# A change to a kernel

A Trainium2 kernel in Tile. Each change is traced through the code before it is run; then its result is given, and at the end why.

## The inputs

From the reference program:

~~~python
kernel_name = 'mk_cond_resid_d2_seqx_r2_08221c'
_drawn_inputs = setup_inputs
def setup_inputs(seed: int=0):
    np.random.seed(seed)
    _w = jnp.asarray
    def _rec_inputs():
        import jax
        import jax.numpy as jnp
        _rk = jax.random.key(seed)
        x = -0.0003929 + 0.9999 * jax.random.normal(jax.random.fold_in(_rk, 1), (4, 1024, 1024), jnp.float32)
        _lenS = 1024 - jax.random.randint(jax.random.fold_in(_rk, 7), (4,), 0, max(1, 1024 // 4) + 1, jnp.int32)
        _lenS2 = 1024 - jax.random.randint(jax.random.fold_in(_rk, 8), (4,), 0, max(1, 1024 // 4) + 1, jnp.int32)
        cond_2048 = 0.00782532 + 1.00527 * jax.random.normal(jax.random.fold_in(_rk, 11), (4, 1024), jnp.float32)
        return (x, cond_2048)
    x, cond_2048 = _rec_inputs()
    def _L0_cond_setup():
        import jax, jax.numpy as jnp
        import numpy as np
        HEADS = 16
        EPS = 1e-06
        def _rms_norm(x, g):
            xf = x.astype(jnp.float32)
            y = xf * jax.lax.rsqrt(jnp.mean(xf * xf, axis=-1, keepdims=True) + EPS)
            return y.astype(x.dtype) * g
        key = jax.random.key(seed)
        ks = jax.random.split(key, 6)
        b, n, dim, emb_dim = (4, 1024, 1024, 1024)
        d_head = dim // HEADS
        return {'x': jax.random.normal(ks[0], (b, n, dim), jnp.float32), 'emb': jax.random.normal(ks[1], (b, 1, emb_dim), jnp.float32), 'W_emb': jax.random.normal(ks[2], (emb_dim, 2 * dim), jnp.float32) * emb_dim ** (-0.5), 'b_emb': jnp.zeros((2 * dim,), jnp.float32), 'g_norm': jnp.ones((dim,), jnp.float32), 'W_qkv': jax.random.normal(ks[3], (dim, 3 * dim), jnp.float32) * dim ** (-0.5), 'g_q': jnp.ones((d_head,), jnp.float32), 'g_k': jnp.ones((d_head,), jnp.float32), 'W_out': jax.random.normal(ks[4], (dim, dim), jnp.float32) * dim ** (-0.5)}
    _L0_cond_all = _L0_cond_setup()
    _L0_cond_in = {k: v for k, v in _L0_cond_all.items() if k in ('W_emb', 'b_emb', 'g_norm', 'W_qkv', 'g_q', 'g_k', 'W_out')}
    del _L0_cond_all
    def _L1_cond_setup():
        import jax, jax.numpy as jnp
        import numpy as np
        key = jax.random.key(seed)
        k1, k2, k3 = jax.random.split(key, 3)
        B, L, D, K = (4, 2048, 1024, 4)
        x = jax.random.normal(k1, (B, L, D), dtype=jnp.float32)
        w = jax.random.normal(k2, (K, 1, D), dtype=jnp.float32) * 0.1
        b = jax.random.normal(k3, (D,), dtype=jnp.float32) * 0.1
        return {'x': x, 'w': w, 'b': b}
    _L1_cond_all = _L1_cond_setup()
    _L1_cond_in = {k: v for k, v in _L1_cond_all.items() if k in ('b',)}
    del _L1_cond_all
    return {'x': x, 'cond_2048': cond_2048, 'L0_cond_W_emb': _L0_cond_in['W_emb'], 'L0_cond_b_emb': _L0_cond_in['b_emb'], 'L0_cond_g_norm': _L0_cond_in['g_norm'], 'L0_cond_W_qkv': _L0_cond_in['W_qkv'], 'L0_cond_g_q': _L0_cond_in['g_q'], 'L0_cond_g_k': _L0_cond_in['g_k'], 'L0_cond_W_out': _L0_cond_in['W_out'], 'L1_cond_b': _L1_cond_in['b']}
def setup_inputs(seed=0):
    import zlib
    import numpy as np
    out = dict(_drawn_inputs(seed))
    spreads = {'L0_cond_b_emb': (0.0, 0.1),
     'L0_cond_g_norm': (1.0, 0.578),
     'L0_cond_g_q': (1.0, 0.6),
     'L0_cond_g_k': (1.0, 0.6)}
    factors = {}
    for name, (base, spread) in spreads.items():
        noise = np.random.default_rng([zlib.crc32(name.encode()), seed]).standard_normal(out[name].shape)
        drawn = base * np.exp(spread * noise) if base else spread * noise
        out[name] = jnp.asarray(drawn.astype(out[name].dtype))
    for name, factor in factors.items():
        out[name] = (out[name] * factor).astype(out[name].dtype)
    return out
~~~

## The kernel

This version passes the check below.

~~~python
import math
from contextlib import ExitStack
from itertools import accumulate
import concourse.bass as bass
import concourse.tile as tile
from concourse import mybir
from concourse.masks import make_identity
from concourse._compat import with_exitstack
F32 = mybir.dt.float32
AF = mybir.ActivationFunctionType
ALU = mybir.AluOpType
AX = mybir.AxisListType
P = 128
HEADS = 16
EPS = 1e-06
@with_exitstack
def kernel_body(
    ctx: ExitStack,
    tc: tile.TileContext,
    x: bass.AP,
    cond: bass.AP,
    w_emb: bass.AP,
    b_emb: bass.AP,
    g_norm: bass.AP,
    w_qkv: bass.AP,
    g_q: bass.AP,
    g_k: bass.AP,
    w_out: bass.AP,
    conv_b: bass.AP,
    out: bass.AP,
):
    nc = tc.nc
    B, N, DIM = x.shape
    D = DIM // HEADS
    NJ = DIM // P
    NT = N // P
    HN = N // 2
    HT = NT // 2
    TAPS = cond.shape[0]
    PAD = TAPS - 1
    W3 = 3 * P
    KH = NJ // 2
    assert 2 * D == P and HN == 512 and B == TAPS
    const = ctx.enter_context(tc.tile_pool(name="const", bufs=1))
    wpool = ctx.enter_context(tc.tile_pool(name="wpool", bufs=1))
    apool = ctx.enter_context(tc.tile_pool(name="apool", bufs=1))
    small = ctx.enter_context(tc.tile_pool(name="small", bufs=2))
    ps_s = ctx.enter_context(tc.tile_pool(name="ps_s", bufs=2, space=bass.MemoryType.PSUM))
    ps_m = ctx.enter_context(tc.tile_pool(name="ps_m", bufs=2, space=bass.MemoryType.PSUM))
    ps_a = ctx.enter_context(tc.tile_pool(name="ps_a", bufs=1, space=bass.MemoryType.PSUM))
    ps_t = ctx.enter_context(tc.tile_pool(name="ps_t", bufs=1, space=bass.MemoryType.PSUM))
    ctx.enter_context(tc.manual_schedule(engines={mybir.EngineType.PE}))
    turn = [0]
    def evacuate(dst, src):
        turn[0] ^= 1
        if turn[0]:
            nc.scalar.copy(dst, src)
        else:
            nc.vector.tensor_copy(dst, src)
    ident = const.tile([P, P], F32, name="ident")
    make_identity(nc, ident)
    ones = const.tile([P, D], F32, name="ones")
    nc.vector.memset(ones, 1.0)
    R_COND, R_G, R_CB, R_BE = 0, TAPS * NJ, (TAPS + 1) * NJ, (TAPS + 2) * NJ
    R_GQ = R_BE + 2 * NJ
    NR = R_GQ + 2
    rows = const.tile([NR, P], F32, name="rows")
    nc.sync.dma_start(rows[R_COND:R_G, :], cond.rearrange("k (j p) -> (k j) p", p=P))
    nc.sync.dma_start(rows[R_G:R_CB, :], g_norm.rearrange("(j p) -> j p", p=P))
    nc.sync.dma_start(rows[R_CB:R_BE, :], conv_b.rearrange("(j p) -> j p", p=P))
    nc.sync.dma_start(rows[R_BE:R_GQ, :], b_emb.rearrange("(j p) -> j p", p=P))
    for i, g in enumerate((g_q, g_k)):
        for h in range(2):
            nc.sync.dma_start(rows[R_GQ + i : R_GQ + i + 1, h * D : (h + 1) * D], g.rearrange("(o d) -> o d", o=1))
    cols_ps = ps_t.tile([P, 512], F32, tag="t", name="cols_ps")
    nc.tensor.transpose(cols_ps[:, :NR], rows, ident[:NR, :NR])
    cols = const.tile([P, NR], F32, name="cols")
    nc.vector.tensor_copy(cols, cols_ps[:, :NR])
    condT = const.tile([P, NJ, B], F32, name="condT")
    nc.vector.tensor_copy(condT, cols[:, R_COND:R_G].rearrange("p (b j) -> p j b", j=NJ))
    gqk = const.tile([P, 1], F32, name="gqk")
    nc.vector.scalar_tensor_tensor(
        gqk,
        cols[:, R_GQ : R_GQ + 1],
        1.0 / math.sqrt(D),
        cols[:, R_GQ + 1 : R_GQ + 2],
        ALU.mult,
        ALU.mult,
    )
    tap_self = const.tile([P, NJ], F32, name="tap_self")
    nc.vector.tensor_scalar_add(tap_self, cols[:, R_COND + PAD * NJ : R_G], 1.0)
    halo = const.tile([P, NJ, PAD], F32, name="halo")
    mod_ps = ps_m.tile([P, 512], F32, tag="m", name="mod_ps")
    mod_ps = mod_ps[:, : 2 * NJ * B].rearrange("p (c b) -> p c b", b=B)
    for c in range(2 * NJ):
        we = apool.tile([P, NJ, P], F32, tag="sp", name=f"we_{c}", bufs=10)
        nc.sync.dma_start(we, w_emb[:, c * P : (c + 1) * P].rearrange("(k p) d -> p k d", p=P))
        for k in range(NJ):
            nc.tensor.matmul(
                mod_ps[:, c, :], we[:, k, :], condT[:, k, :], start=(k == 0), stop=(k == NJ - 1)
            )
    mod = const.tile([P, 2 * NJ, B], F32, name="mod")
    nc.vector.tensor_add(
        mod, mod_ps, cols[:, R_BE:R_GQ].unsqueeze(2).to_broadcast([P, 2 * NJ, B])
    )
    gain = const.tile([P, NJ, B], F32, name="gain")
    nc.vector.scalar_tensor_tensor(
        gain,
        mod[:, :NJ, :],
        1.0,
        cols[:, R_G:R_CB].unsqueeze(2).to_broadcast([P, NJ, B]),
        ALU.add,
        ALU.mult,
    )
    def rsqrt_(t):
        nc.scalar.activation(t, t, AF.Sqrt)
        nc.vector.reciprocal(t, t)
    class Quarter:
        def __init__(self, b, q, xnT):
            self.b, self.q, self.xnT = b, q, xnT
        def load(self):
            b, q = self.b, self.q
            ss = small.tile([P, 2, 2], F32, tag="ss", name=f"ss_{b}_{q}")
            rn = small.tile([P, 2], F32, tag="rn", name=f"rn_{b}_{q}")
            self.xt = {}
            for i in range(2):
                t0 = (2 * q + i) * P
                for g in range(2):
                    xt = apool.tile([P, HN], F32, tag="x", name=f"xt_{b}_{q}_{i}_{g}", bufs=9)
                    nc.sync.dma_start(xt, x[b, t0 : t0 + P, g * HN : (g + 1) * HN])
                    sq = apool.tile([P, HN], F32, tag="x", name=f"xsq_{b}_{q}_{i}_{g}", bufs=9)
                    nc.scalar.activation(sq, xt, AF.Square, accum_out=ss[:, i, g : g + 1])
                    self.xt[i, g] = xt
            nc.vector.tensor_add(rn, ss[:, :, 0], ss[:, :, 1])
            nc.vector.tensor_scalar(rn, rn, 1.0 / DIM, EPS, ALU.mult, ALU.add)
            rsqrt_(rn)
            for i in range(2):
                for g in range(2):
                    nc.vector.tensor_scalar_mul(self.xt[i, g], self.xt[i, g], rn[:, i : i + 1])
        def chunks(self, g):
            b, q = self.b, self.q
            tp = ps_s.tile([P, 4, 2 * P], F32, tag="s", name=f"xtp_{b}_{q}_{g}")
            for jj in range(4):
                for i in range(2):
                    nc.tensor.transpose(
                        tp[:, jj, i * P : (i + 1) * P], self.xt[i, g][:, jj * P : (jj + 1) * P], ident
                    )
            for jj in range(4):
                j = 4 * g + jj
                dst = self.xnT[:, j, q * 2 * P : (q + 1) * 2 * P]
                s, t = gain[:, j, b : b + 1], mod[:, NJ + j, b : b + 1]
                if jj // 2:
                    nc.scalar.activation(dst, tp[:, jj, :], AF.Identity, bias=t, scale=s)
                else:
                    nc.vector.tensor_scalar(dst, tp[:, jj, :], s, t, ALU.mult, ALU.add)
    class Pair:
        def __init__(self, b, c):
            self.b, self.c = b, c
            self.qk = {}
        def load(self):
            b, c = self.b, self.c
            self.w = []
            for kh in range(2):
                w = wpool.tile([P, KH, W3], F32, tag="w", name=f"w_{b}_{c}_{kh}", bufs=3)
                for s in range(3):
                    col = s * DIM + c * P
                    nc.sync.dma_start(
                        w[:, :, s * P : (s + 1) * P],
                        w_qkv[kh * HN : (kh + 1) * HN, col : col + P].rearrange("(k p) d -> p k d", p=P),
                    )
                self.w.append(w)
        def begin(self):
            b, c = self.b, self.c
            self.v = apool.tile([P, NT, P], F32, tag="v", name=f"v_{b}_{c}", bufs=3)
            self.qT = apool.tile([P, N], F32, tag="qT", name=f"qT_{b}_{c}", bufs=2)
            self.kT = apool.tile([P, N], F32, tag="kT", name=f"kT_{b}_{c}", bufs=2)
        def project(self, t, kh):
            b, c = self.b, self.c
            if kh == 0:
                self.pm = ps_m.tile([P, 512], F32, tag="m", name=f"pqkv_{b}_{c}_{t}")
            pm = self.pm
            for k in range(kh * KH, (kh + 1) * KH):
                nc.tensor.matmul(
                    pm[:, :W3],
                    xn[b][:, k, t * P : (t + 1) * P],
                    self.w[k // KH][:, k % KH, :],
                    start=(k == 0),
                    stop=(k == NJ - 1),
                )
            if kh == 0:
                return
            g = t // HT
            if t % HT == 0:
                self.qk[g] = apool.tile([P, HT, 2 * P], F32, tag="qk", name=f"qk_{b}_{c}_{g}", bufs=2)
            nc.scalar.copy(self.qk[g][:, t % HT, :], pm[:, : 2 * P])
            nc.vector.tensor_copy(self.v[:, t, :], pm[:, 2 * P : W3])
            if t % HT == HT - 1:
                self.normalize(g)
        def normalize(self, g):
            b, c = self.b, self.c
            qk = self.qk[g].rearrange("p t (h d) -> p (t h) d", d=D)
            ms = small.tile([P, 4 * HT], F32, tag="ms", name=f"ms_{b}_{c}_{g}")
            for i in range(2):
                sq = apool.tile([P, 2 * HT, D], F32, tag="x", name=f"sq_{b}_{c}_{g}_{i}", bufs=9)
                part = qk[:, 2 * HT * i : 2 * HT * (i + 1), :]
                nc.gpsimd.tensor_tensor(sq, part, part, ALU.mult)
                nc.vector.tensor_reduce(ms[:, 2 * HT * i : 2 * HT * (i + 1)], sq, AX.X, ALU.add)
            nc.vector.tensor_scalar(ms, ms, 1.0 / D, EPS, ALU.mult, ALU.add)
            rsqrt_(ms)
            nc.vector.tensor_mul(qk, qk, ms.unsqueeze(2).to_broadcast([P, 4 * HT, D]))
        def transposes(self, g):
            b, c = self.b, self.c
            cols_ = slice(g * HN, (g + 1) * HN)
            for s, dst in ((1, self.kT), (0, self.qT)):
                tp = ps_t.tile([P, 512], F32, tag="t", name=f"qkt_{b}_{c}_{g}_{s}")
                for i in range(HT):
                    nc.tensor.transpose(
                        tp[:, i * P : (i + 1) * P], self.qk[g][:, i, s * P : (s + 1) * P], ident
                    )
                if s:
                    nc.vector.tensor_scalar_mul(dst[:, cols_], tp, gqk)
                else:
                    nc.scalar.copy(dst[:, cols_], tp)
    class Unit:
        def __init__(self, pr, half):
            self.pr, self.half = pr, half
            self.name = f"{pr.b}_{pr.c}_{half}"
            self.sp = []
        def scores(self, kts):
            pr = self.pr
            for kt in kts:
                ps = ps_s.tile([P, 2, HN], F32, tag="s", name=f"s_{self.name}_{kt}")
                for h in range(2):
                    nc.tensor.matmul(
                        ps[:, h, :],
                        pr.kT[h * D : (h + 1) * D, kt * P : (kt + 1) * P],
                        pr.qT[h * D : (h + 1) * D, self.half * HN : (self.half + 1) * HN],
                        start=True,
                        stop=True,
                    )
                sp = apool.tile([P, 2, HN], F32, tag="sp", name=f"sp_{self.name}_{kt}", bufs=10)
                nc.scalar.copy(sp, ps)
                self.sp.append(sp)
                if kt == 1:
                    self.mx = apool.tile([P, 2, HN], F32, tag="mx", name=f"mx_{self.name}", bufs=1)
                if kt:
                    nc.vector.tensor_max(self.mx, self.mx if kt > 1 else self.sp[0], sp)
        def maximum(self):
            tp = ps_s.tile([P, 2 * HT, P], F32, tag="s", name=f"mxt_{self.name}")
            mx = self.mx.rearrange("p h (t q) -> p (h t) q", q=P)
            for i in range(2 * HT):
                nc.tensor.transpose(tp[:, i, :], mx[:, i, :], ident)
            self.m = small.tile([P, 2 * HT], F32, tag="m", name=f"m_{self.name}")
            nc.vector.tensor_reduce(self.m, tp, AX.X, ALU.max)
        def softmax(self):
            mb = ps_s.tile([P, 2 * HT, P], F32, tag="s", name=f"mb_{self.name}")
            for i in range(2 * HT):
                nc.tensor.transpose(mb[:, i, :], self.m[:, i : i + 1].to_broadcast([P, P]), ident)
            mb = mb.rearrange("p (h t) q -> p h (t q)", h=2)
            self.sum = apool.tile([P, 2, HN], F32, tag="sum", name=f"sum_{self.name}", bufs=1)
            for kt in range(NT):
                sp = self.sp[kt]
                nc.vector.tensor_sub(sp, sp, mb)
                nc.scalar.activation(sp, sp, AF.Exp)
                if kt:
                    nc.gpsimd.tensor_tensor(self.sum, self.sum if kt > 1 else self.sp[0], sp, ALU.add)
        def values(self, kts):
            if kts[0] == 0:
                self.pav = ps_a.tile([P, HN], F32, tag="a", name=f"pav_{self.name}")
            for kt in kts:
                for h in range(2):
                    nc.tensor.matmul(
                        self.pav[h * D : (h + 1) * D, :],
                        self.pr.v[:, kt, h * D : (h + 1) * D],
                        self.sp[kt][:, h, :],
                        start=(kt == 0),
                        stop=(kt == NT - 1),
                    )
        def finish(self):
            b, c = self.pr.b, self.pr.c
            tot = ps_t.tile([P, HN], F32, tag="t", name=f"tot_{self.name}")
            for h in range(2):
                nc.tensor.matmul(
                    tot[h * D : (h + 1) * D, :], ones, self.sum[:, h, :], start=True, stop=True
                )
            rec = apool.tile([P, HN], F32, tag="rec", name=f"rec_{self.name}", bufs=1)
            nc.vector.reciprocal(rec, tot)
            if self.half == 0:
                oTs[b, c] = apool.tile([P, N], F32, tag="oT", name=f"oT_{b}_{c}", bufs=9)
            nc.vector.tensor_mul(oTs[b, c][:, self.half * HN : (self.half + 1) * HN], self.pav, rec)
    class Out:
        def __init__(self, b, j, half):
            self.b, self.j, self.half = b, j, half
            self.name = f"{b}_{j}_{half}"
        def load(self):
            b, j, half = self.b, self.j, self.half
            js = slice(j * P, (j + 1) * P)
            self.w = []
            for kh in range(2):
                w = wpool.tile([P, KH, P], F32, tag="wo", name=f"wo_{self.name}_{kh}", bufs=3)
                nc.sync.dma_start(w, w_out[kh * HN : (kh + 1) * HN, js].rearrange("(k p) d -> p k d", p=P))
                self.w.append(w)
            d = self.w[j // KH][:, j % KH, :]
            nc.vector.tensor_add(d, d, ident)
            self.xc = apool.tile([P, HT, P], F32, tag="x", name=f"xc_{self.name}", bufs=9)
            nc.sync.dma_start(
                self.xc, x[b, half * HN : (half + 1) * HN, js].rearrange("(t p) d -> p t d", p=P)
            )
        def product(self, kh):
            b, j, half = self.b, self.j, self.half
            if kh == 0:
                self.pm = ps_m.tile([P, 512], F32, tag="m", name=f"po_{self.name}")
            for k in range(kh * KH, (kh + 1) * KH):
                nc.tensor.matmul(
                    self.pm,
                    self.w[kh][:, k % KH, :],
                    oTs[b, k][:, half * HN : (half + 1) * HN],
                    start=(k == 0),
                    stop=False,
                )
            if kh == 0:
                return
            for i in range(HT):
                nc.tensor.matmul(
                    self.pm[:, i * P : (i + 1) * P],
                    self.xc[:, i, :],
                    ident,
                    start=False,
                    stop=(i == HT - 1),
                )
            x1 = apool.tile([P, PAD + HN], F32, tag="x1", name=f"x1_{self.name}", bufs=2)
            if half:
                nc.vector.tensor_copy(x1[:, :PAD], halo[:, j, :])
            else:
                nc.vector.memset(x1[:, :PAD], 0.0)
            nc.scalar.copy(x1[:, PAD:], self.pm)
            self.y = apool.tile([P, HN], F32, tag="x", name=f"y_{self.name}", bufs=9)
            nc.scalar.activation(
                self.y,
                self.pm,
                AF.Identity,
                bias=cols[:, R_CB + j : R_CB + j + 1],
                scale=tap_self[:, j : j + 1],
            )
            for k in range(PAD - 1, -1, -1):
                r = R_COND + k * NJ + j
                nc.vector.scalar_tensor_tensor(
                    self.y, x1[:, k : k + HN], cols[:, r : r + 1], self.y, ALU.mult, ALU.add
                )
            if half == 0:
                nc.vector.tensor_copy(halo[:, j, :], x1[:, HN : HN + PAD])
        def store(self):
            b, j, half = self.b, self.j, self.half
            tp = ps_t.tile([P, 512], F32, tag="t", name=f"otp_{self.name}")
            for i in range(HT):
                nc.tensor.transpose(
                    tp[:, i * P : (i + 1) * P], self.y[:, i * P : (i + 1) * P], ident
                )
            ot = apool.tile([P, HT, P], F32, tag="x", name=f"ot_{self.name}", bufs=9)
            evacuate(ot.rearrange("p t d -> p (t d)"), tp)
            nc.gpsimd.dma_start(
                out[b, half * HN : (half + 1) * HN, j * P : (j + 1) * P].rearrange("(t p) d -> p t d", p=P), ot
            )
    SHARES = (0.06, 0.15, 0.06, 0.17, 0.16, 0.40)
    xn, oTs, pairs, quarters = {}, {}, {}, {}
    def outs(b, half, js):
        pieces, late = [], None
        for j in js:
            o = Out(b, j, half)
            pieces.append((0.0, o.load))
            pieces.append((3.5, lambda o=o: o.product(0)))
            if late is not None:
                pieces.append((0.4, late))
            pieces.append((3.9, lambda o=o: o.product(1)))
            late = o.store
        pieces.append((0.4, late))
        return pieces
    def start_batch(b):
        xn[b] = apool.tile([P, NJ, N], F32, tag="xnT", name=f"xnT_{b}", bufs=1)
        for q in range(4):
            quarters[b, q] = Quarter(b, q, xn[b])
    order = [(b, c) for b in range(B) for c in range(NJ)]
    def between(n, half):
        b, c = order[n]
        pieces = []
        if half == 0:
            pieces.append((0.0, lambda: pairs[b, c].transposes(1)))
        nxt = order[n + 1] if n + 1 < len(order) else None
        if nxt is not None:
            if half == 0:
                pr = pairs[nxt] = Pair(*nxt)
                pieces.append((0.0, pr.load))
                if nxt[1] == 0:
                    start_batch(nxt[0])
            pr = pairs[nxt]
            if nxt[1] == 0:
                for q in (2 * half, 2 * half + 1):
                    pieces.append((0.0, quarters[nxt[0], q].load))
                    for g in range(2):
                        pieces.append((0.9, lambda q=q, g=g: quarters[nxt[0], q].chunks(g)))
            if half == 0:
                pieces.append((0.0, pr.begin))
            else:
                pieces.append((0.9, lambda: pr.transposes(0)))
            pieces += [
                (2.6, lambda t=t, kh=kh: pr.project(t, kh))
                for t in range(half * HT, (half + 1) * HT)
                for kh in range(2)
            ]
        if b > 0 and 2 * c + half < 3:
            js = [(0, 0, 5), (0, 5, 8, 1, 0, 2), (1, 2, 8)][2 * c + half]
            for i in range(0, len(js), 3):
                pieces += outs(b - 1, js[i], range(js[i + 1], js[i + 2]))
        if nxt is None and half == 1:
            pieces += outs(b, 0, range(NJ))
        return pieces
    def cut(pieces, empty):
        ends = list(accumulate((0.0,) * empty + SHARES[empty:]))
        total = sum(t for t, _ in pieces)
        stretches, done = [[] for _ in SHARES], 0.0
        for t, piece in pieces:
            at = (done + t / 2) / max(total, 1e-9) * ends[-1]
            stretches[next((i for i, e in enumerate(ends) if at < e), len(ends) - 1)].append(piece)
            done += t
        return stretches
    start_batch(0)
    first = pairs[order[0]] = Pair(*order[0])
    first.load()
    first.begin()
    for q in range(4):
        quarters[0, q].load()
        for g in range(2):
            quarters[0, q].chunks(g)
        for t in (2 * q, 2 * q + 1):
            first.project(t, 0)
            first.project(t, 1)
    first.transposes(0)
    last = None
    for n in range(len(order)):
        for half in range(2):
            unit = Unit(pairs[order[n]], half)
            ends = n == len(order) - 1 and half == 1
            stretches = iter(cut(between(n, half), 2 if ends else 0))
            def fill():
                for piece in next(stretches):
                    piece()
            unit.scores((0, 1))
            if last is not None:
                last.values(range(0, HT))
            fill()
            unit.scores((2, 3))
            fill()
            unit.scores((4, 5))
            if last is not None:
                last.values(range(HT, NT))
                last.finish()
            fill()
            unit.scores((6, 7))
            fill()
            unit.maximum()
            fill()
            unit.softmax()
            fill()
            last = unit
    last.values(range(NT))
    last.finish()
    for _, piece in outs(B - 1, 1, range(NJ)):
        piece()
_INS = [
    "x",
    "cond_2048",
    "L0_cond_W_emb",
    "L0_cond_b_emb",
    "L0_cond_g_norm",
    "L0_cond_W_qkv",
    "L0_cond_g_q",
    "L0_cond_g_k",
    "L0_cond_W_out",
    "L1_cond_b",
]
_OUTS = [((4, 1024, 1024), "float32")]
def kernel(**inputs):
    import numpy as _np
    import concourse.bacc as _bacc
    import concourse.tile as _tile
    from concourse import mybir as _mybir
    from concourse.bass_utils import run_bass_kernel_spmd as _run
    nc = _bacc.Bacc("TRN2", target_bir_lowering=False, num_devices=1)
    arrays, args = {}, []
    for name in _INS:
        a = _np.ascontiguousarray(inputs[name])
        arrays[f"in_{name}_dram"] = a
        args.append(nc.dram_tensor(f"in_{name}_dram", a.shape, _mybir.dt.from_np(a.dtype), kind="ExternalInput").ap())
    for i, (shape, dtype) in enumerate(_OUTS):
        dt = _mybir.dt.from_np(_np.dtype(dtype))
        args.append(nc.dram_tensor(f"out_{i}_dram", shape, dt, kind="ExternalOutput").ap())
    with _tile.TileContext(nc) as tc:
        kernel_body(tc, *args)
    r = _run(nc, [arrays], core_ids=[0])
    return r.results[0]["out_0_dram"]
~~~

## The check

Each version is built for the chip and then run in the instruction-level simulator with its race detector on. The run must end, and the outputs must be finite and agree with the reference within bounds. A version can fail by a data race, a semaphore race, a deadlock, NaN or inf, wrong values, a read of memory that it has not written, or a refusal by the build. The simulator fills memory that was never written with NaN and refuses most reads of bytes that still belong to an earlier tile. Tile gives a tile its slot at its first write; tiles of one tag take their slots in the order in which the code first writes them, while other ready work may be reordered; a deadlock over slots is found when the kernel is built. The race detector takes semaphore waits and drains, with what follows from them, as order. Queue order serves between TensorE's matmuls and transposes, except in the row-tile case below; on another engine it does not order a compute instruction's write after an earlier compute instruction's read, whatever the distance. It also counts as data races, when nothing orders them, two engines on one PSUM bank and 32-partition quadrant, reads included; two matmuls from different row tiles of one tiling mode into one bank and quadrant; and two Pool instructions in which different Q7 cores both read or both write the same 16 partitions, the cores being counted from each operand's start partition. A wait on an engine's compute instruction covers its earlier compute instructions. Most reads of SBUF or PSUM bytes last written under another tensor's name are refused, padding included.

## Change 1, to the kernel above

~~~diff
--- before.py
+++ after.py
@@ -116,8 +116,8 @@
         nc.scalar.activation(t, t, AF.Sqrt)
         nc.vector.reciprocal(t, t)
     class Quarter:
-        def __init__(self, b, q, xnT):
-            self.b, self.q, self.xnT = b, q, xnT
+        def __init__(self, b, q):
+            self.b, self.q = b, q
         def load(self):
             b, q = self.b, self.q
             ss = small.tile([P, 2, 2], F32, tag="ss", name=f"ss_{b}_{q}")
@@ -126,9 +126,9 @@
             for i in range(2):
                 t0 = (2 * q + i) * P
                 for g in range(2):
-                    xt = apool.tile([P, HN], F32, tag="x", name=f"xt_{b}_{q}_{i}_{g}", bufs=9)
+                    xt = apool.tile([P, HN], F32, tag="x", name=f"xt_{b}_{q}_{i}_{g}", bufs=8)
                     nc.sync.dma_start(xt, x[b, t0 : t0 + P, g * HN : (g + 1) * HN])
-                    sq = apool.tile([P, HN], F32, tag="x", name=f"xsq_{b}_{q}_{i}_{g}", bufs=9)
+                    sq = apool.tile([P, HN], F32, tag="junk", name=f"xsq_{b}_{q}_{i}_{g}", bufs=1)
                     nc.scalar.activation(sq, xt, AF.Square, accum_out=ss[:, i, g : g + 1])
                     self.xt[i, g] = xt
             nc.vector.tensor_add(rn, ss[:, :, 0], ss[:, :, 1])
@@ -145,9 +145,11 @@
                     nc.tensor.transpose(
                         tp[:, jj, i * P : (i + 1) * P], self.xt[i, g][:, jj * P : (jj + 1) * P], ident
                     )
+            if g == 0:
+                self.xnT = apool.tile([P, NJ, 2 * P], F32, tag="xnT", name=f"xnT_{b}_{q}", bufs=4)
             for jj in range(4):
                 j = 4 * g + jj
-                dst = self.xnT[:, j, q * 2 * P : (q + 1) * 2 * P]
+                dst = self.xnT[:, j, :]
                 s, t = gain[:, j, b : b + 1], mod[:, NJ + j, b : b + 1]
                 if jj // 2:
                     nc.scalar.activation(dst, tp[:, jj, :], AF.Identity, bias=t, scale=s)
@@ -172,8 +174,7 @@
         def begin(self):
             b, c = self.b, self.c
             self.v = apool.tile([P, NT, P], F32, tag="v", name=f"v_{b}_{c}", bufs=3)
-            self.qT = apool.tile([P, N], F32, tag="qT", name=f"qT_{b}_{c}", bufs=2)
-            self.kT = apool.tile([P, N], F32, tag="kT", name=f"kT_{b}_{c}", bufs=2)
+            self.qT, self.kT = {}, {}
         def project(self, t, kh):
             b, c = self.b, self.c
             if kh == 0:
@@ -182,7 +183,7 @@
             for k in range(kh * KH, (kh + 1) * KH):
                 nc.tensor.matmul(
                     pm[:, :W3],
-                    xn[b][:, k, t * P : (t + 1) * P],
+                    quarters[b, t // 2].xnT[:, k, t % 2 * P : (t % 2 + 1) * P],
                     self.w[k // KH][:, k % KH, :],
                     start=(k == 0),
                     stop=(k == NJ - 1),
@@ -201,26 +202,26 @@
             qk = self.qk[g].rearrange("p t (h d) -> p (t h) d", d=D)
             ms = small.tile([P, 4 * HT], F32, tag="ms", name=f"ms_{b}_{c}_{g}")
             for i in range(2):
-                sq = apool.tile([P, 2 * HT, D], F32, tag="x", name=f"sq_{b}_{c}_{g}_{i}", bufs=9)
-                part = qk[:, 2 * HT * i : 2 * HT * (i + 1), :]
-                nc.gpsimd.tensor_tensor(sq, part, part, ALU.mult)
+                sq = apool.tile([P, 2 * HT, D], F32, tag="x", name=f"sq_{b}_{c}_{g}_{i}", bufs=8)
+                nc.scalar.activation(sq, qk[:, 2 * HT * i : 2 * HT * (i + 1), :], AF.Square)
                 nc.vector.tensor_reduce(ms[:, 2 * HT * i : 2 * HT * (i + 1)], sq, AX.X, ALU.add)
             nc.vector.tensor_scalar(ms, ms, 1.0 / D, EPS, ALU.mult, ALU.add)
             rsqrt_(ms)
             nc.vector.tensor_mul(qk, qk, ms.unsqueeze(2).to_broadcast([P, 4 * HT, D]))
-        def transposes(self, g):
+        def transposes(self, g, s):
             b, c = self.b, self.c
-            cols_ = slice(g * HN, (g + 1) * HN)
-            for s, dst in ((1, self.kT), (0, self.qT)):
-                tp = ps_t.tile([P, 512], F32, tag="t", name=f"qkt_{b}_{c}_{g}_{s}")
-                for i in range(HT):
-                    nc.tensor.transpose(
-                        tp[:, i * P : (i + 1) * P], self.qk[g][:, i, s * P : (s + 1) * P], ident
-                    )
-                if s:
-                    nc.vector.tensor_scalar_mul(dst[:, cols_], tp, gqk)
-                else:
-                    nc.scalar.copy(dst[:, cols_], tp)
+            tp = ps_t.tile([P, HN], F32, tag="t", name=f"qkt_{b}_{c}_{g}_{s}")
+            for i in range(HT):
+                nc.tensor.transpose(
+                    tp[:, i * P : (i + 1) * P], self.qk[g][:, i, s * P : (s + 1) * P], ident
+                )
+            tag = ("qT", "kT")[s]
+            dst = apool.tile([P, HN], F32, tag=tag, name=f"{tag}_{b}_{c}_{g}", bufs=3)
+            if s:
+                nc.vector.tensor_scalar_mul(dst, tp, gqk)
+            else:
+                nc.scalar.copy(dst, tp)
+            (self.qT, self.kT)[s][g] = dst
     class Unit:
         def __init__(self, pr, half):
             self.pr, self.half = pr, half
@@ -233,8 +234,8 @@
                 for h in range(2):
                     nc.tensor.matmul(
                         ps[:, h, :],
-                        pr.kT[h * D : (h + 1) * D, kt * P : (kt + 1) * P],
-                        pr.qT[h * D : (h + 1) * D, self.half * HN : (self.half + 1) * HN],
+                        pr.kT[kt // HT][h * D : (h + 1) * D, kt % HT * P : (kt % HT + 1) * P],
+                        pr.qT[self.half][h * D : (h + 1) * D, :],
                         start=True,
                         stop=True,
                     )
@@ -285,9 +286,9 @@
                 )
             rec = apool.tile([P, HN], F32, tag="rec", name=f"rec_{self.name}", bufs=1)
             nc.vector.reciprocal(rec, tot)
-            if self.half == 0:
-                oTs[b, c] = apool.tile([P, N], F32, tag="oT", name=f"oT_{b}_{c}", bufs=9)
-            nc.vector.tensor_mul(oTs[b, c][:, self.half * HN : (self.half + 1) * HN], self.pav, rec)
+            oT = apool.tile([P, HN], F32, tag="oT", name=f"oT_{self.name}", bufs=22)
+            nc.vector.tensor_mul(oT, self.pav, rec)
+            oTs[b, c, self.half] = oT
     class Out:
         def __init__(self, b, j, half):
             self.b, self.j, self.half = b, j, half
@@ -302,7 +303,7 @@
                 self.w.append(w)
             d = self.w[j // KH][:, j % KH, :]
             nc.vector.tensor_add(d, d, ident)
-            self.xc = apool.tile([P, HT, P], F32, tag="x", name=f"xc_{self.name}", bufs=9)
+            self.xc = apool.tile([P, HT, P], F32, tag="x", name=f"xc_{self.name}", bufs=8)
             nc.sync.dma_start(
                 self.xc, x[b, half * HN : (half + 1) * HN, js].rearrange("(t p) d -> p t d", p=P)
             )
@@ -314,7 +315,7 @@
                 nc.tensor.matmul(
                     self.pm,
                     self.w[kh][:, k % KH, :],
-                    oTs[b, k][:, half * HN : (half + 1) * HN],
+                    oTs[b, k, half],
                     start=(k == 0),
                     stop=False,
                 )
@@ -328,13 +329,13 @@
                     start=False,
                     stop=(i == HT - 1),
                 )
-            x1 = apool.tile([P, PAD + HN], F32, tag="x1", name=f"x1_{self.name}", bufs=2)
+            x1 = apool.tile([P, PAD + HN], F32, tag="x1", name=f"x1_{self.name}", bufs=1)
             if half:
                 nc.vector.tensor_copy(x1[:, :PAD], halo[:, j, :])
             else:
                 nc.vector.memset(x1[:, :PAD], 0.0)
             nc.scalar.copy(x1[:, PAD:], self.pm)
-            self.y = apool.tile([P, HN], F32, tag="x", name=f"y_{self.name}", bufs=9)
+            self.y = apool.tile([P, HN], F32, tag="x", name=f"y_{self.name}", bufs=8)
             nc.scalar.activation(
                 self.y,
                 self.pm,
@@ -356,64 +357,85 @@
                 nc.tensor.transpose(
                     tp[:, i * P : (i + 1) * P], self.y[:, i * P : (i + 1) * P], ident
                 )
-            ot = apool.tile([P, HT, P], F32, tag="x", name=f"ot_{self.name}", bufs=9)
+            ot = apool.tile([P, HT, P], F32, tag="x", name=f"ot_{self.name}", bufs=8)
             evacuate(ot.rearrange("p t d -> p (t d)"), tp)
             nc.gpsimd.dma_start(
                 out[b, half * HN : (half + 1) * HN, j * P : (j + 1) * P].rearrange("(t p) d -> p t d", p=P), ot
             )
     SHARES = (0.06, 0.15, 0.06, 0.17, 0.16, 0.40)
-    xn, oTs, pairs, quarters = {}, {}, {}, {}
-    def outs(b, half, js):
-        pieces, late = [], None
-        for j in js:
-            o = Out(b, j, half)
-            pieces.append((0.0, o.load))
-            pieces.append((3.5, lambda o=o: o.product(0)))
-            if late is not None:
-                pieces.append((0.4, late))
-            pieces.append((3.9, lambda o=o: o.product(1)))
-            late = o.store
-        pieces.append((0.4, late))
+    LEAD = 2
+    quarters, pairs, oTs, outs = {}, {}, {}, {}
+    NB = 2 * NJ
+    NTILES = B * NJ * NT
+    def ahead(T):
+        n, t = divmod(T, NT)
+        b, c = divmod(n, NJ)
+        pieces = []
+        if t == 0:
+            pairs[b, c] = Pair(b, c)
+            pieces.append((0.0, pairs[b, c].load))
+        if c == 0 and t % 2 == 0:
+            quarters[b, t // 2] = Quarter(b, t // 2)
+            pieces.append((0.0, quarters[b, t // 2].load))
         return pieces
-    def start_batch(b):
-        xn[b] = apool.tile([P, NJ, N], F32, tag="xnT", name=f"xnT_{b}", bufs=1)
-        for q in range(4):
-            quarters[b, q] = Quarter(b, q, xn[b])
-    order = [(b, c) for b in range(B) for c in range(NJ)]
-    def between(n, half):
-        b, c = order[n]
+    def tile(T):
+        n, t = divmod(T, NT)
+        b, c = divmod(n, NJ)
+        pr = pairs[b, c]
         pieces = []
-        if half == 0:
-            pieces.append((0.0, lambda: pairs[b, c].transposes(1)))
-        nxt = order[n + 1] if n + 1 < len(order) else None
-        if nxt is not None:
-            if half == 0:
-                pr = pairs[nxt] = Pair(*nxt)
-                pieces.append((0.0, pr.load))
-                if nxt[1] == 0:
-                    start_batch(nxt[0])
-            pr = pairs[nxt]
-            if nxt[1] == 0:
-                for q in (2 * half, 2 * half + 1):
-                    pieces.append((0.0, quarters[nxt[0], q].load))
-                    for g in range(2):
-                        pieces.append((0.9, lambda q=q, g=g: quarters[nxt[0], q].chunks(g)))
-            if half == 0:
-                pieces.append((0.0, pr.begin))
+        if t == 0:
+            pieces.append((0.0, pr.begin))
+        if c == 0 and t % 2 == 0:
+            for g in range(2):
+                pieces.append((0.9, lambda g=g: quarters[b, t // 2].chunks(g)))
+        for kh in range(2):
+            pieces.append((2.6, lambda kh=kh: pr.project(t, kh)))
+        return pieces
+    def after(T):
+        T -= LEAD
+        n, t = divmod(T, NT)
+        if T < 0 or t % HT != HT - 1:
+            return []
+        pr = pairs[divmod(n, NJ)]
+        return [(0.45, lambda s=s: pr.transposes(t // HT, s)) for s in (1, 0)]
+    def out_pieces(b, i):
+        o = outs[b, i] = Out(b, i % NJ, i // NJ)
+        return [(0.0, o.load), (3.5, lambda: o.product(0)), (3.9, lambda: o.product(1))]
+    def merge(a, b):
+        out, ta, tb = [], sum(t for t, _ in a) or 1.0, sum(t for t, _ in b) or 1.0
+        a, b, da, db = list(a), list(b), 0.0, 0.0
+        while a or b:
+            if not b or (a and da / ta <= db / tb):
+                da += a[0][0]
+                out.append(a.pop(0))
             else:
-                pieces.append((0.9, lambda: pr.transposes(0)))
-            pieces += [
-                (2.6, lambda t=t, kh=kh: pr.project(t, kh))
-                for t in range(half * HT, (half + 1) * HT)
-                for kh in range(2)
-            ]
-        if b > 0 and 2 * c + half < 3:
-            js = [(0, 0, 5), (0, 5, 8, 1, 0, 2), (1, 2, 8)][2 * c + half]
-            for i in range(0, len(js), 3):
-                pieces += outs(b - 1, js[i], range(js[i + 1], js[i + 2]))
-        if nxt is None and half == 1:
-            pieces += outs(b, 0, range(NJ))
-        return pieces
+                db += b[0][0]
+                out.append(b.pop(0))
+        return out
+    AHEAD = 3
+    plan = [2, 1, 1, 1, 1, 1, 1, 1, 1, 1, 1, 1, 1, 1, 1, 0]
+    last_plan = [2, 1, 1, 1, 1, 1, 1, 1, 1, 1, 0, 1, 0, 1, 3, 0]
+    assert sum(plan) == NB and sum(last_plan) == NB and len(plan) == NB
+    def between(p):
+        b, i = divmod(p, NB)
+        stream, other = [], []
+        for T in range(4 * p + NT + LEAD, 4 * p + NT + LEAD + 4):
+            if T + AHEAD < NTILES:
+                stream += ahead(T + AHEAD)
+            if T < NTILES:
+                stream += tile(T)
+            if T < NTILES + LEAD:
+                stream += after(T)
+        if b:
+            pl = last_plan if b == B - 1 else plan
+            late = None
+            for k in range(sum(pl[:i]), sum(pl[: i + 1])):
+                other += out_pieces(b - 1, k)
+                if late is not None:
+                    other.append((0.45, late))
+                late = outs[b - 1, k].store
+            other += [(0.0, lambda: None), (0.45, late)] if late is not None else []
+        return merge(stream, other)
     def cut(pieces, empty):
         ends = list(accumulate((0.0,) * empty + SHARES[empty:]))
         total = sum(t for t, _ in pieces)
@@ -423,49 +445,60 @@
             stretches[next((i for i, e in enumerate(ends) if at < e), len(ends) - 1)].append(piece)
             done += t
         return stretches
-    start_batch(0)
-    first = pairs[order[0]] = Pair(*order[0])
-    first.load()
-    first.begin()
-    for q in range(4):
-        quarters[0, q].load()
-        for g in range(2):
-            quarters[0, q].chunks(g)
-        for t in (2 * q, 2 * q + 1):
-            first.project(t, 0)
-            first.project(t, 1)
-    first.transposes(0)
+    def run(pieces):
+        for _, piece in pieces:
+            piece()
+    run(ahead(0) + ahead(2))
+    for T in range(NT + LEAD):
+        if T >= 1:
+            run(ahead(T + AHEAD))
+        run(tile(T))
+        run(after(T))
     last = None
-    for n in range(len(order)):
-        for half in range(2):
-            unit = Unit(pairs[order[n]], half)
-            ends = n == len(order) - 1 and half == 1
-            stretches = iter(cut(between(n, half), 2 if ends else 0))
-            def fill():
-                for piece in next(stretches):
-                    piece()
-            unit.scores((0, 1))
-            if last is not None:
-                last.values(range(0, HT))
-            fill()
-            unit.scores((2, 3))
-            fill()
-            unit.scores((4, 5))
-            if last is not None:
-                last.values(range(HT, NT))
-                last.finish()
-            fill()
-            unit.scores((6, 7))
-            fill()
-            unit.maximum()
-            fill()
-            unit.softmax()
-            fill()
-            last = unit
+    for p in range(B * NB):
+        unit = Unit(pairs[divmod(p // 2, NJ)], p % 2)
+        ends = p == B * NB - 1
+        if ends:
+            pieces, late = [], None
+            for k in range(NJ):
+                pieces += out_pieces(B - 1, k)
+                if late is not None:
+                    pieces.append((0.45, late))
+                late = outs[B - 1, k].store
+            pieces.append((0.45, late))
+        else:
+            pieces = between(p)
+        stretches = iter(cut(pieces, 2 if ends else 0))
+        def fill():
+            for piece in next(stretches):
+                piece()
+        unit.scores((0, 1))
+        if last is not None:
+            last.values(range(0, HT))
+        fill()
+        unit.scores((2, 3))
+        fill()
+        unit.scores((4, 5))
+        if last is not None:
+            last.values(range(HT, NT))
+            last.finish()
+        fill()
+        unit.scores((6, 7))
+        fill()
+        unit.maximum()
+        fill()
+        unit.softmax()
+        fill()
+        last = unit
     last.values(range(NT))
     last.finish()
-    for _, piece in outs(B - 1, 1, range(NJ)):
-        piece()
+    late = None
+    for k in range(NJ, NB):
+        run(out_pieces(B - 1, k))
+        if late is not None:
+            late()
+        late = outs[B - 1, k].store
+    late()
 _INS = [
     "x",
     "cond_2048",
~~~

### Trace

1. Hunks in order.
- `Quarter`: loses its shared `xnT`. `xt` stays on tag "x" with bufs 9→8, and the square scratch moves to tag "junk" (bufs=1).
- `chunks`: a per-quarter `xnT` [128,8,256], bufs=4.
- `begin`: `qT`/`kT` become dicts.
- `project`: reads `quarters[b, t // 2].xnT`.
- `normalize`: squares on ScalarE instead of GpSimd, scratch on tag "x".
- `transposes(g, s)`: one [128,512] tile per half, tags qT/kT, bufs=3.
- `scores`: indexes by half.
- `finish`: `oT` per half, bufs=22.
- `Out`: `xc`, `y`, `ot` on "x" with bufs=8; `x1` bufs=1.
- Driver: rewritten around tile numbers T with LEAD=2, AHEAD=3, `plan` and `merge`.

2. Space, in bytes per partition.
- apool: sp 40960, x 16384, junk 2048, xnT 32768, v 12288, qT 6144, kT 6144, qk 8192, mx 4096, sum 4096, rec 2048, oT 45056, x1 2060, in all 182284.
- wpool: 18432+6144=24576.
- const is about 2240 and small about 320, padding included.
- The total is about 209420 against about 208 KiB, so it fits with some 3.4 KB left. PSUM is still 4+2+1+1 = 8 banks.

3. Do the indices reach the right data? Prologue T=0..9: `tile(0..9)` projects pair 0 fully and t=0,1 of pair 1. `after(5)` and `after(9)` transpose halves 0 and 1 of pair 0. Unit 0 therefore has kT[0], kT[1] and qT[0]. `between(p)` covers T=4p+10..4p+13. At p=1, T=17 gives T-LEAD=15, t=7, so pair 1's half 1 is ready for unit 2. At p=61, T=257 gives 255, the last pair. The indices hold.

4. kT with 3 slots: pair n+1 half 1 takes the slot of pair n half 0. That half is last read by `unit.scores((2, 3))` of unit 2n+1, and the transposes sit at the end of that unit's pieces, after those scores on the PE. qT half 0 is last read in unit 2n. qk with 2 slots: half 0 is read by `after(5)` before tile 8 rewrites it. xnT: quarter 0 of batch 1 is written at T=64, and its slot was last read at T=57. All of these orders are sound.

5. New operands: `nc.scalar.activation(sq, ..., AF.Square)` reads and writes SBUF on ScalarE, which is legal. The local `def tile(T)` hides only the module name, and the annotation was evaluated earlier. In `merge`, `out` is local to that function. The row tiles of `scores` write separate banks (`ps[:, h, :]` is 2 KiB each), as before.

6. "w" has 3 slots, and pair n+1 is loaded at T=8n+5, before pair n's last projection at 8n+7. Its second tile waits for `self.w[0]` of pair n. Projections do not depend on that DMA, and wo loads are another tag, which may be scheduled ahead. No cycle arises from this tag.

7. Tag "x", 8 slots, first written in code order: who holds slots around a batch change? `ahead(T + AHEAD)` loads quarter q at T=2q-3 (relative to the batch), and its `chunks` run at T=2q. When quarter q is loaded, quarter q-1 is still unconsumed. Two quarters are 2×4 = 8 tiles, the whole tag.

8. Batch 0→1 in p=13 (b=0): no outs are merged. At T=63 quarter 1 is loaded and `normalize` needs two "x" slots. They come from quarter 0's chunks at T=64. Between these the PE has nothing that depends on `sq`, since the transposes come at T=65. This passes, with no spare slot.

9. Batch 1→2, p=29: `divmod(29, 16)` gives b=1, i=13, and `plan[13]` = 1, so one Out of batch 0 is merged. T=126..129.
Stream weights: project(126) ×2; load of quarter 1 (ahead(130)); project(127) ×2 with `normalize`; `begin`; `chunks(0)` and `chunks(1)` of quarter 0 (0.9 each); project(128) ×2; load of quarter 2 (`ahead(132)`: t=4, c=0); project(129) ×2; then `after(129)`, where T-LEAD=127, t=7: two transposes of 0.45. The total is 20.8+1.8+0.9=23.5.
Other: load 0, product(0) 3.5, product(1) 3.9, no-op 0, store 0.45; total 7.85.

10. Running `merge`: project(126,0) (0.11); Out load and product(0) (0.446); project(126,1), quarter 1's load, project(127,0), project(127,1) (0.4426, still ≤0.446), `begin`, `chunks(0)` (0.481); product(1) (0.943); `chunks(1)`, project(128) ×2, quarter 2's load, project(129,0) (0.851), project(129,1) (22.6/23.5=0.962). Now 0.962 > 0.943, so the no-op and the store come next, and only then the two `transposes`. `cut` keeps this order.

11. The "x" order is thus: xc, quarter 1 ×4, sq ×2, y, quarter 2 ×4, ot. Early part: quarter 0 (4) + xc + quarter 1 (4) is 9, so the last tile of quarter 1 waits for `chunks(0)` on the PE. That depends on nothing later. sq, sq and y follow as `chunks(0)`, product(1) and `chunks(1)` release slots. Progress continues.

12. At the store: quarter 1 holds 4. Quarter 2 takes 4, the last of them once y is released by the store's transposes. That is 8 of 8. `ot` is next in the tag and needs a ninth slot. The first of these eight to be released are quarter 1's, read by `nc.tensor.transpose(... self.xt[i, g] ...)` in tile(130), which belongs to p=30.

13. Can the PE reach tile(130)? After the store's four transposes into `tp = ps_t.tile([P, 512], F32, tag="t", name=f"otp_...")`, that bank is released only by `evacuate(ot..., tp)`, which needs the `ot` slot. The next stream piece on the PE is `pr.transposes(t // HT, s)` for pair 15, whose `tp` has the same tag "t" in `ps_t`, bufs=1. It waits for the evacuation. The PE is under `manual_schedule`, so tile(130)'s chunks cannot move ahead of it. Cycle: PE transposes → ps_t slot → `ot` evacuation → "x" slot → quarter 1's chunks → PE behind those transposes.

14. Could `ot` overtake quarter 2? Tag order forbids it, since the quarter 2 load is written earlier in the code. Could y or sq supply the slot? sq's slots and y's are already counted as quarter 2's. The square scratch is on "junk" and neither helps nor hurts. p=45 (b=2, i=13) repeats the same pattern.

15. Weighing: addresses, values, space and engine legality close. The slot cycle at p=29 rests on `bufs=8` with two quarters prefetched, and on the single `ps_t` bank under a fixed PE order. It does not depend on timing. The forecast is a deadlock over slots found at the build.

Verdict before the run: it deadlocks (chance of passing: 7 in 100).

### Result

The version deadlocked.

~~~text
DeadlockException: Deadlock detected!
Tile w_2_1_1_7495 (needed by I-7496, InstDMACopy from kernel.py::169) is waiting for a slot of tag 'w' of pool 'wpool' (bufs=3); all of that tag's slots are held by w_2_0_0_6853, w_2_0_1_6857, w_2_1_0_7491.
Tile wo_1_0_0_1_7786 (needed by I-7787, InstDMACopy from kernel.py::302) is waiting for a slot of tag 'wo' of pool 'wpool' (bufs=3); all of that tag's slots are held by wo_0_7_1_0_7257, wo_0_7_1_1_7259, wo_1_0_0_0_7784.
Tile x1_1_0_0_7849 (needed by I-7850, InstMemset from kernel.py::336) is waiting for a slot of tag 'x1' of pool 'apool' (bufs=1); all of that tag's slots are held by x1_0_7_1_7411.
Tile qkt_1_7_1_1_7208 (needed by I-7209, InstMatmult from kernel.py::215) is waiting for a slot of tag 't' of pool 'ps_t' (bufs=1); all of that tag's slots are held by otp_0_6_1_7200.
Tile ot_0_6_1_7205 (needed by I-7206, InstTensorCopy from kernel.py::57) is waiting for a slot of tag 'x' of pool 'apool' (bufs=8); all of that tag's slots are held by xt_2_1_0_0_7017, xt_2_1_0_1_7021, xt_2_1_1_0_7025, xt_2_1_1_1_7029, xt_2_2_0_0_7165, xt_2_2_0_1_7169, xt_2_2_1_0_7173, xt_2_2_1_1_7177.
If the tiles on a line above must be live at the same time, raise bufs= for their tag or give some of them another tag.
  line 530, in kernel: with _tile.TileContext(nc) as tc:
~~~

## Trying a fix

Steps 11 to 13 found it: `ot_0_6_1` needs a ninth slot of tag "x" while quarters 1 and 2 of batch 2 (`xt_2_1_*`, `xt_2_2_*`) hold all 8; `qkt_1_7_1_1` waits behind `otp_0_6_1`. The tag must supply nine slots, and space permits it.

~~~diff
--- before.py
+++ after.py
@@ -127,5 +127,5 @@
                 t0 = (2 * q + i) * P
                 for g in range(2):
-                    xt = apool.tile([P, HN], F32, tag="x", name=f"xt_{b}_{q}_{i}_{g}", bufs=8)
+                    xt = apool.tile([P, HN], F32, tag="x", name=f"xt_{b}_{q}_{i}_{g}", bufs=9)
                     nc.sync.dma_start(xt, x[b, t0 : t0 + P, g * HN : (g + 1) * HN])
                     sq = apool.tile([P, HN], F32, tag="junk", name=f"xsq_{b}_{q}_{i}_{g}", bufs=1)
@@ -203,5 +203,5 @@
             ms = small.tile([P, 4 * HT], F32, tag="ms", name=f"ms_{b}_{c}_{g}")
             for i in range(2):
-                sq = apool.tile([P, 2 * HT, D], F32, tag="x", name=f"sq_{b}_{c}_{g}_{i}", bufs=8)
+                sq = apool.tile([P, 2 * HT, D], F32, tag="x", name=f"sq_{b}_{c}_{g}_{i}", bufs=9)
                 nc.scalar.activation(sq, qk[:, 2 * HT * i : 2 * HT * (i + 1), :], AF.Square)
                 nc.vector.tensor_reduce(ms[:, 2 * HT * i : 2 * HT * (i + 1)], sq, AX.X, ALU.add)
@@ -304,5 +304,5 @@
             d = self.w[j // KH][:, j % KH, :]
             nc.vector.tensor_add(d, d, ident)
-            self.xc = apool.tile([P, HT, P], F32, tag="x", name=f"xc_{self.name}", bufs=8)
+            self.xc = apool.tile([P, HT, P], F32, tag="x", name=f"xc_{self.name}", bufs=9)
             nc.sync.dma_start(
                 self.xc, x[b, half * HN : (half + 1) * HN, js].rearrange("(t p) d -> p t d", p=P)
@@ -336,5 +336,5 @@
                 nc.vector.memset(x1[:, :PAD], 0.0)
             nc.scalar.copy(x1[:, PAD:], self.pm)
-            self.y = apool.tile([P, HN], F32, tag="x", name=f"y_{self.name}", bufs=8)
+            self.y = apool.tile([P, HN], F32, tag="x", name=f"y_{self.name}", bufs=9)
             nc.scalar.activation(
                 self.y,
@@ -358,5 +358,5 @@
                     tp[:, i * P : (i + 1) * P], self.y[:, i * P : (i + 1) * P], ident
                 )
-            ot = apool.tile([P, HT, P], F32, tag="x", name=f"ot_{self.name}", bufs=8)
+            ot = apool.tile([P, HT, P], F32, tag="x", name=f"ot_{self.name}", bufs=9)
             evacuate(ot.rearrange("p t d -> p (t d)"), tp)
             nc.gpsimd.dma_start(
~~~

At p=29 and p=45 the two quarters hold 8 slots and `ot` takes the ninth once y is released. In the next unit quarters 2 and 3 plus `xc` fill nine, but `product(1)` releases `xc` without needing a later tile. The total rises by 2048 to about 211468 bytes of about 208 KiB, leaving a thin margin. A fault hidden after p=29 is the other risk; the oT and kT counts recount cleanly, so a pass is likely. Chance of passing: 87 in 100.

The patched version passed the check.

The run confirms that nine slots of tag "x" let the build order every unit, p=29 and p=45 included; the patched version was not run on a chip. The patch cures the fault and adds no order. It gives up the cut from 9 to 8 slots, 2048 bytes per partition. Writing `ot` to tag "junk" is another place to mend, but no run tested it.

## Why change 1 failed

The deciding rule is stated in the check: tiles of one tag are first written in the order in which the code writes them. So `ot` cannot go before a prefetched quarter, and with `manual_schedule` the PE cannot go past the transpose that waits for `ps_t`.

Before change 1 each quarter's `load` stood directly before its own `chunks` in the list of pieces. In the order of the code, no second quarter was written to tag "x" before the reads of the quarter before it.

On a chip. The build stops while the instructions are being ordered, so no program exists and nothing reaches a chip.

The trace in hindsight. The forecast was right, and steps 9 to 13 decided it. Recounted, the stream is 8×2.6 + 1.8 + 0.9 = 23.5 and the other list 7.85. Since 22.6/23.5 = 0.962 exceeds 7.4/7.85 = 0.943, the store does come before the two transposes.

The result settles the question of step 14: `ot` could not overtake quarter 2. The failing run stopped at the first cycle, so the repeat at p=45 was not seen there; the patched version builds past both places. That it builds also agrees with the room that step 2 found for one more slot.

To carry over. When a prefetch distance grows or a shared tag shrinks, count the tiles still unread, prefetched or not, at each later first write of that tag. If they fill it, follow what the waiting write holds up, here an evacuation and its PSUM slot, and see whether the in-order PE reaches the releasing reads without it.
